# Second attention stage: normalisation of the turned output moved from the Vector engine to GpSimd, with a ScalarE copy out of PSUM and new semaphores

A Trainium2 kernel in raw Bass, reviewed for correctness before it was run.

## The reference

~~~python
import numpy as np
import jax
import jax.numpy as jnp
def _softmax(x, axis=-1):
    return jax.nn.softmax(x, axis=axis)
def _gelu(x):
    return jax.nn.gelu(x, approximate=True)
def _silu(x):
    return jax.nn.silu(x)
def _sigmoid(x):
    return jax.nn.sigmoid(x)
def _layernorm(x, axis=-1, eps=1e-05):
    m = jnp.mean(x, axis=axis, keepdims=True)
    v = jnp.var(x, axis=axis, keepdims=True)
    return (x - m) / jnp.sqrt(v + eps)
def _scatter_add(tgt, idx, src, axis=0):
    return tgt.at[idx].add(src)
def _segment_sum(src, seg, n):
    return jax.ops.segment_sum(src, seg, n)
kernel_name = 'mk_conv_attn_hybrid_d2_conv_nhwc768_r4_7e7bc7'
def setup_inputs(seed: int=0):
    np.random.seed(seed)
    _w = jnp.asarray
    def _rec_inputs():
        import jax
        import jax.numpy as jnp
        _gk = jax.random.key(seed)
        x = -0.0001538 + 1 * jax.random.normal(jax.random.fold_in(_gk, 1), (8, 32, 32, 192), jnp.float32)
        return x
    x = _rec_inputs()
    def _L0_conv_setup():
        import jax, jax.numpy as jnp
        import numpy as np
        NUM_HEADS = 12
        def _rel_pos_table(size, rel_pos):
            coords = jnp.arange(size)[:, None] - jnp.arange(size)[None, :] + (size - 1)
            return rel_pos[coords]
        key = jax.random.key(seed)
        ks = jax.random.split(key, 5)
        B, H, W, C = (8, 32, 32, 192)
        hd = C // NUM_HEADS
        x = jax.random.normal(ks[0], (B, H, W, C), dtype=jnp.float32)
        qkv_w = jax.random.normal(ks[1], (C, 3 * C), dtype=jnp.float32) * 0.02
        qkv_b = jnp.zeros((3 * C,), dtype=jnp.float32)
        proj_w = jax.random.normal(ks[2], (C, C), dtype=jnp.float32) * 0.02
        proj_b = jnp.zeros((C,), dtype=jnp.float32)
        rel_pos_h = jax.random.normal(ks[3], (2 * H - 1, hd), dtype=jnp.float32) * 0.02
        rel_pos_w = jax.random.normal(ks[4], (2 * W - 1, hd), dtype=jnp.float32) * 0.02
        return {'x': x, 'qkv_w': qkv_w, 'qkv_b': qkv_b, 'proj_w': proj_w, 'proj_b': proj_b, 'rel_pos_h': rel_pos_h, 'rel_pos_w': rel_pos_w}
    _L0_conv_all = _L0_conv_setup()
    _L0_conv_in = {k: v for k, v in _L0_conv_all.items() if k in ('qkv_w', 'qkv_b', 'proj_w', 'proj_b', 'rel_pos_h', 'rel_pos_w')}
    del _L0_conv_all
    def _L1_attn_setup():
        import jax, jax.numpy as jnp
        import numpy as np
        HIDDEN = 192
        HEADS = 12
        HEAD_DIM = HIDDEN // HEADS
        NORM = float(np.sqrt(HIDDEN))
        key = jax.random.key(seed)
        ks = jax.random.split(key, 7)
        B, S, H = (8, 256, HIDDEN)
        scale = 0.02
        return {'hidden_states': jax.random.normal(ks[0], (B, S, H), dtype=jnp.float32), 'Wq': jax.random.normal(ks[1], (H, H), dtype=jnp.float32) * scale, 'bq': jax.random.normal(ks[2], (H,), dtype=jnp.float32) * scale, 'Wk': jax.random.normal(ks[3], (H, H), dtype=jnp.float32) * scale, 'bk': jax.random.normal(ks[4], (H,), dtype=jnp.float32) * scale, 'Wv': jax.random.normal(ks[5], (H, H), dtype=jnp.float32) * scale, 'bv': jax.random.normal(ks[6], (H,), dtype=jnp.float32) * scale}
    _L1_attn_all = _L1_attn_setup()
    _L1_attn_in = {k: v for k, v in _L1_attn_all.items() if k in ('Wq', 'bq', 'Wk', 'bk', 'Wv', 'bv')}
    del _L1_attn_all
    def _L1_ffn_setup():
        import jax, jax.numpy as jnp
        import numpy as np
        E, D, H = (16, 192, 192)
        B, N = (32, 197)
        key = jax.random.key(seed)
        ks = jax.random.split(key, 7)
        s = 0.02
        return {'x': jax.random.normal(ks[0], (B, N, D), dtype=jnp.float32), 'W1': jax.random.normal(ks[1], (E, H, D), dtype=jnp.float32) * s, 'b1': jax.random.normal(ks[2], (E, H), dtype=jnp.float32) * s, 'W2': jax.random.normal(ks[3], (E, D, H), dtype=jnp.float32) * s, 'b2': jax.random.normal(ks[4], (E, D), dtype=jnp.float32) * s, 'Wg': jax.random.normal(ks[5], (E, D), dtype=jnp.float32) * s, 'bg': jnp.zeros((E,), dtype=jnp.float32)}
    _L1_ffn_all = _L1_ffn_setup()
    _L1_ffn_in = {k: v for k, v in _L1_ffn_all.items() if k in ('W1', 'b1', 'W2', 'b2', 'Wg', 'bg')}
    del _L1_ffn_all
    return {'x': x, 'L0_conv_qkv_w': _L0_conv_in['qkv_w'], 'L0_conv_qkv_b': _L0_conv_in['qkv_b'], 'L0_conv_proj_w': _L0_conv_in['proj_w'], 'L0_conv_proj_b': _L0_conv_in['proj_b'], 'L0_conv_rel_pos_h': _L0_conv_in['rel_pos_h'], 'L0_conv_rel_pos_w': _L0_conv_in['rel_pos_w'], 'L1_attn_Wq': _L1_attn_in['Wq'], 'L1_attn_bq': _L1_attn_in['bq'], 'L1_attn_Wk': _L1_attn_in['Wk'], 'L1_attn_bk': _L1_attn_in['bk'], 'L1_attn_Wv': _L1_attn_in['Wv'], 'L1_attn_bv': _L1_attn_in['bv'], 'L1_ffn_W1': _L1_ffn_in['W1'], 'L1_ffn_b1': _L1_ffn_in['b1'], 'L1_ffn_W2': _L1_ffn_in['W2'], 'L1_ffn_b2': _L1_ffn_in['b2'], 'L1_ffn_Wg': _L1_ffn_in['Wg'], 'L1_ffn_bg': _L1_ffn_in['bg']}
def reference(x, L0_conv_qkv_w, L0_conv_qkv_b, L0_conv_proj_w, L0_conv_proj_b, L0_conv_rel_pos_h, L0_conv_rel_pos_w, L1_attn_Wq, L1_attn_bq, L1_attn_Wk, L1_attn_bk, L1_attn_Wv, L1_attn_bv, L1_ffn_W1, L1_ffn_b1, L1_ffn_W2, L1_ffn_b2, L1_ffn_Wg, L1_ffn_bg):
    import jax
    import jax.numpy as jnp
    def _L0_conv_ref(x, qkv_w, qkv_b, proj_w, proj_b, rel_pos_h, rel_pos_w):
        import jax, jax.numpy as jnp
        import numpy as np
        NUM_HEADS = 12
        def _rel_pos_table(size, rel_pos):
            coords = jnp.arange(size)[:, None] - jnp.arange(size)[None, :] + (size - 1)
            return rel_pos[coords]
        B, H, W, C = x.shape
        nh = NUM_HEADS
        hd = C // nh
        scale = hd ** (-0.5)
        L = H * W
        qkv = x.reshape(B, L, C) @ qkv_w + qkv_b
        qkv = qkv.reshape(B, L, 3, nh, hd).transpose(2, 0, 3, 1, 4)
        q, k, v = (qkv[0], qkv[1], qkv[2])
        attn = jnp.einsum('bhqd,bhkd->bhqk', q * scale, k)
        Rh = _rel_pos_table(H, rel_pos_h)
        Rw = _rel_pos_table(W, rel_pos_w)
        rq = q.reshape(B, nh, H, W, hd)
        rel_h = jnp.einsum('bnhwd,hkd->bnhwk', rq, Rh)
        rel_w = jnp.einsum('bnhwd,wkd->bnhwk', rq, Rw)
        attn = (attn.reshape(B, nh, H, W, H, W) + rel_h[..., :, None] + rel_w[..., None, :]).reshape(B, nh, L, L)
        attn = jax.nn.softmax(attn, axis=-1)
        out = jnp.einsum('bhqk,bhkd->bhqd', attn, v)
        out = out.reshape(B, nh, H, W, hd).transpose(0, 2, 3, 1, 4).reshape(B, H, W, C)
        return out @ proj_w + proj_b
    def _L1_attn_ref(hidden_states, Wq, bq, Wk, bk, Wv, bv):
        import jax, jax.numpy as jnp
        import numpy as np
        HIDDEN = 192
        HEADS = 12
        HEAD_DIM = HIDDEN // HEADS
        NORM = float(np.sqrt(HIDDEN))
        B, S, H = hidden_states.shape
        def heads(x):
            return x.reshape(B, S, HEADS, HEAD_DIM).transpose(0, 2, 1, 3)
        q = heads(hidden_states @ Wq + bq)
        k = heads(hidden_states @ Wk + bk)
        v = heads(hidden_states @ Wv + bv)
        scores = jnp.einsum('bhqd,bhkd->bhqk', q, k) / NORM
        probs = jax.nn.softmax(scores, axis=-1)
        ctx = jnp.einsum('bhqk,bhkd->bhqd', probs, v)
        return ctx.transpose(0, 2, 1, 3).reshape(B, S, H)
    def _L1_ffn_ref(x, W1, b1, W2, b2, Wg, bg):
        import jax, jax.numpy as jnp
        import numpy as np
        E, D, H = (16, 192, 192)
        B, N = (32, 197)
        Bx, Nx, Dx = x.shape
        t = x.reshape(-1, Dx)
        logits = t @ Wg.T + bg
        idx = jnp.argmax(logits, axis=-1)
        out = jnp.zeros_like(t)
        for e in range(W1.shape[0]):
            mask = (idx == e).astype(t.dtype)[:, None]
            h = jax.nn.gelu(t @ W1[e].T + b1[e], approximate=False)
            y = h @ W2[e].T + b2[e]
            out = out + mask * y
        return out.reshape(Bx, Nx, Dx)
    def _gn(v, G=32, eps=1e-05):
        B_, H_, W_, C_ = v.shape
        g = v.reshape(B_, H_, W_, G, C_ // G)
        m = jnp.mean(g, axis=(1, 2, 4), keepdims=True)
        s = jnp.var(g, axis=(1, 2, 4), keepdims=True)
        return ((g - m) / jnp.sqrt(s + eps)).reshape(v.shape)
    def _ln_c(v, eps=1e-06):
        m = jnp.mean(v, axis=-1, keepdims=True)
        s = jnp.var(v, axis=-1, keepdims=True)
        return (v - m) / jnp.sqrt(s + eps)
    def _ln_t(v, eps=1e-05):
        m = jnp.mean(v, axis=-1, keepdims=True)
        s = jnp.var(v, axis=-1, keepdims=True)
        return (v - m) / jnp.sqrt(s + eps)
    def _to_tokens(v):
        B_, H_, W_, C_ = v.shape
        return v.reshape(B_, H_ * W_, C_)
    def _from_tokens(t, like):
        return t.reshape(like.shape)
    x = x + _L0_conv_ref(_gn(x), L0_conv_qkv_w, L0_conv_qkv_b, L0_conv_proj_w, L0_conv_proj_b, L0_conv_rel_pos_h, L0_conv_rel_pos_w)
    t = _to_tokens(x)
    t = t + _L1_attn_ref(_ln_t(t), L1_attn_Wq, L1_attn_bq, L1_attn_Wk, L1_attn_bk, L1_attn_Wv, L1_attn_bv)
    t = t + _L1_ffn_ref(_ln_t(t), L1_ffn_W1, L1_ffn_b1, L1_ffn_W2, L1_ffn_b2, L1_ffn_Wg, L1_ffn_bg)
    x = _from_tokens(t, x)
    return x
_drawn_inputs = setup_inputs
def setup_inputs(seed=0):
    import zlib
    import numpy as np
    out = dict(_drawn_inputs(seed))
    spreads = {'L0_conv_qkv_b': (0.0, 0.1), 'L0_conv_proj_b': (0.0, 0.1), 'L1_ffn_bg': (0.0, 0.1)}
    factors = {'L0_conv_qkv_w': 8.0,
     'L0_conv_rel_pos_h': 8.0,
     'L0_conv_rel_pos_w': 8.0,
     'L1_attn_Wq': 8.0,
     'L1_attn_bq': 64.0,
     'L1_attn_Wk': 8.0,
     'L1_attn_bk': 64.0,
     'L1_ffn_b1': 8.0,
     'L1_ffn_b2': 2.785,
     'L1_attn_bv': 2.683}
    for name, (base, spread) in spreads.items():
        noise = np.random.default_rng([zlib.crc32(name.encode()), seed]).standard_normal(out[name].shape)
        drawn = base * np.exp(spread * noise) if base else spread * noise
        out[name] = jnp.asarray(drawn.astype(out[name].dtype))
    for name, factor in factors.items():
        out[name] = (out[name] * factor).astype(out[name].dtype)
    return out
~~~

## The kernel before

This version passed the check below.

Parts that the change does not touch are left out, as marked.

~~~python
from contextlib import ExitStack
import concourse.bass as bass
import numpy as np
from concourse import mybir
F32 = mybir.dt.float32
F16 = mybir.dt.float16
I32 = mybir.dt.int32
ALU = mybir.AluOpType
ACT = mybir.ActivationFunctionType
AX = mybir.AxisListType
P = 128
B, HI, WI, C = 8, 32, 32, 192
L = HI * WI
T = B * L
NH, HD = 12, 16
GH = 4
NG = NH // GH
STEPS = B * NG
CC = C // 2
KT = L // P
QH = L // 512
VW = 2 * HD
REL = HI + WI
PAIR = 2 * L
ROUNDS = T // PAIR
NCH = 3
GROUPS = 32
MAXSCALE = 64.0
E_N = 16
# ... lines 30 to 34 left out
def attention(nc, name, rel, scale, QK, RL, RLH, VN, OD, onehot_dram, head, early=None):
    QR = (3 if rel else 4) * HD
    R = QR + (2 * WI if rel else 0)
    RH = R + 1
    KR = RH + (8 if rel else 0)
    NA = 2 if rel else 1
    MR = 64
    BLK = QH * KT
    UNITS = GH * KT
    HALVES = 2 * UNITS
    PER_BLK = HALVES // BLK
    MAXBLK = BLK - 3
    EARLY = PER_BLK * (BLK - MAXBLK)
    ITERS = STEPS // 2
    with ExitStack() as ctx:
        def sb(n, shape, dt):
            return ctx.enter_context(nc.sbuf_tensor(f"{name}_{n}", shape, dt))
        def sem(n):
            return ctx.enter_context(nc.semaphore(f"{name}_{n}"))
        if rel:
            A = [[sb(f"qrows{i}_{c}", [KR, GH, L], F16) for c in range(NA)] for i in range(2)]
            K = [sb(f"krows{i}", [KR, GH, L], F16) for i in range(2)]
            AM = [head.AM, [sb(f"qmax1_{h}", [P, 2, L], F16) for h in range(2)]]
        else:
            A = [[sb(f"qrows{i}", [KR, GH, L], F16)] for i in range(2)]
            K = [sb(f"krows{i}", [KR, GH, L], F16) for i in range(2)]
            AM = [head.AM, [sb("qmax1", [P, 2, L], F16)] * 2]
        KM = [head.KM, sb("kmax1", [P, 2, L], F16)]
        V = [sb(f"v{i}", [P, KT, GH, VW], F32) for i in range(2)]
        PT = sb("probs", [P, 2, GH, 512], F32)
        MX = [head.MX, sb("halfmax1", [P, UNITS, 2], F32)]
        MC, MT, ident = head.MC, head.MT, head.ident
        OT = sb("outT", [P, QH, 512], F32)
        RC = sb("recip", [P, 4 * GH, 1], F32)
        OS = sb("out", [P, QH, 4 * GH, HD], F32)
        psS = ctx.enter_context(nc.psum_tensor(f"{name}_psS", [P, 4, 512], F32))
        psR = ctx.enter_context(nc.psum_tensor(f"{name}_psR", [P, 3, 512], F32))
        psO = ctx.enter_context(nc.psum_tensor(f"{name}_psO", [P, 512], F32))
# ... lines 73 to 89 left out
        TERMS = ((0, 0), (0, 1), (1, 0)) if rel else ((0, 0), (0, 1), (1, 0), (1, 1))
        NLOAD = ((NA + 1) * 3 + NA * 3 + 2) if rel else 2 * 4 + 2
        NLOADM = 2 * (2 + 2 + 3) if rel else 2 * 2 * 4
        NROW = NA
        CONSTS = 16 * 2 * (11 if rel else 1)
        NREL = 6
        SCORES, PVS, HALFS = 2 * BLK, BLK, QH
# ... lines 97 to 110 left out
        FIRST = [("max", j, 0) for j in range(HALVES)] + [("rows",)] + [("max", j, 1) for j in range(EARLY)]
        PROLOGUE = len(FIRST)
# ... lines 113 to 121 left out
        JOBS_FIRST, N_FIRST = number(True, False)
        JOBS, N_BODY = number(False, False)
        JOBS_LAST, _ = number(False, True)
        BASE0 = PROLOGUE
        BASE1 = PROLOGUE + N_FIRST
        def base_of(i):
            return BASE1 + (i - 1) * N_BODY
        def slot_of(n):
# ... lines 130 to 133 left out
        SHIFT = (1 - (BASE1 - 1)) % 3
# ... lines 135 to 151 left out
        def _(pool):
# ... lines 153 to 204 left out
            for blk in range(12, BLK):
                load(0, 0, blk)
            pool.wait_ge(ring_free, HALVES + 4)
            def step(s, u, last):
                for blk in range(BLK):
# ... lines 210 to 219 left out
        def _(sp):
            def row_of_maxima(buf, free):
                sp.wait_ge(ring_free, free)
                for c in range(NA):
                    sp.dma_start(A[buf][c][R:R + 1, :, :].rearrange("o h (t q) -> o (h t) q", q=P), MT[:, :])\
                      .then_inc(mrow, 16)
            def rel_rows(s, buf, blk):
# ... lines 227 to 229 left out
                sp.dma_start(A[buf][c][RH:RH + 8, :, cols],
                             RLH[s, kt].rearrange("i (k h) t -> (i k) h t", h=GH)[:, :, cols]).then_inc(relrow[c], 16)
            def store(s, qh, base, n):
                sp.wait_ge(ring_free, base + n + 4)
                sp.dma_start(OD[s][:, 4 * qh:4 * qh + 4, :],
                             OS[:, qh, :, :].rearrange("p (t h) d -> p t (h d)", t=4)).then_inc(stored[qh], 16)
            for qh in range(QH):
                nc.sync.sem_inc(stored[qh], 16)
# ... lines 238 to 259 left out
            def step(i, u, jobs, base, first, last):
# ... lines 261 to 264 left out
                for blk in range(BLK):
# ... lines 266 to 270 left out
                    if early is not None and last and u == 0 and blk == 6:
                        for qh in range(QH):
                            sp.wait_ge(stored[qh], 16 + 16 * 2 * NG)
                    if early is not None and last and u == 0 and blk in range(6, 12):
                        sp.wait_ge(pvdone, s * PVS + blk + 2)
# ... lines 276 to 291 left out
            for qh in range(QH):
                sp.wait_ge(stored[qh], 16 * STEPS + 16)
        @block.tensor
        def _(pe):
            def job(jn, j, base, slot, free, buf, halves, rows):
                pe.wait_ge(ring_free, base + free)
                if j[0] == "max":
                    r, half, p, qt, _ = max_of(j[1])
# ... lines 300 to 306 left out
                else:
                    pe.wait_ge(otc, halves + QH * j[1] + j[2] + 2)
                    for qt in range(4):
                        mm = nc.tensor.transpose(psR[:, slot, P * qt:P * qt + P],
                                                 OT[:, j[2], P * qt:P * qt + P], ident[:, :])
                mm.then_inc(ring_full, 1)
            def scores_pair(buf, kt, qh, pair, n, pairs):
                pe.wait_ge(exped, pairs + n + 1)
# ... lines 315 to 320 left out
            def pv(buf, blk, blks, halves):
# ... lines 322 to 328 left out
                mm.then_inc(pvdone, 1)
            def step(i, u, jobs, base, first, last, slot, free):
                s = 2 * i + u
                blks, halves = s * BLK, s * QH
# ... lines 333 to 377 left out
        def _(act):
            head.wait_projected(act)
            nc.scalar.sem_inc(exped, 2)
            nc.scalar.sem_inc(otc, 1)
            def copy_out(s, qh, before):
                act.wait_ge(pvdone, s * PVS + KT * (qh + 1) + 2)
                if before is not None:
                    act.wait_ge(ring_free, before + 4)
                nc.scalar.copy(OT[:, qh, :], psO[:, :]).then_inc(otc, 1)
            def step(i, u, first, last, before):
                s = 2 * i + u
                for n in range(2 * BLK):
# ... lines 390 to 399 left out
                if last and u == 1:
                    copy_out(s, 1, before(u, 1))
            def before_first(u, qh):
                if u == 0:
                    return None
                return BASE0 + back_number(JOBS_FIRST, 0, 0, 0) if qh == 0 else BASE0 + back_number(JOBS_FIRST, 1, -1, 1)
            def before_in(base, prior, prior_jobs, jobs):
                def f(u, qh):
                    if qh == 0:
# ... lines 409 to 425 left out
        def _(dve):
            nc.vector.sem_inc(pvdone, 2)
            nc.vector.sem_inc(ring_free, 3)
            def job(jn, j, base, slot, buf, steps):
                dve.wait_ge(ring_full, base + jn + 1)
                if j[0] == "max":
                    r, half, p, qt, unit = max_of(j[1])
                    mx = MX[(buf + j[2]) % 2]
                    nc.vector.tensor_reduce(mx[:, unit, half:half + 1], psR[:, slot, :], AX.X, ALU.max)\
                        .then_inc(ring_free, 1)
                    if j[1] == HALVES - 1:
                        dve.wait_ge(ring_free, base + jn + 4)
                        nc.vector.tensor_tensor(MC[:, :], mx[:, :, 0], mx[:, :, 1], ALU.max).then_inc(maxed, 1)
                elif j[0] == "rows":
                    if steps is not None:
                        dve.wait_ge(mrow, steps * (16 * NROW) + 16 * NROW)
                    nc.vector.tensor_scalar(MT[:, :], psR[0:UNITS, slot, 0:P], -1.0 / MAXSCALE, None, ALU.mult)\
                        .then_inc(ring_free, 1)
                else:
                    qh, half = j[2], steps * QH + j[1] * QH + j[2]
                    o = psR[:, slot, :].rearrange("p (x v) -> p x v", v=VW)
                    dve.wait_ge(ring_free, base + jn + 3)
                    nc.vector.reciprocal(RC[:, :, :], o[:, :, HD:HD + 1]).then_inc(recips, 1)
                    dve.wait_ge(recips, half + 1)
                    dve.wait_ge(stored[qh], steps * 16 + (16 * j[1] + 16))
                    nc.vector.tensor_tensor(OS[:, qh, :, :], o[:, :, 0:HD], RC[:, :, :].to_broadcast([P, 4 * GH, HD]),
                                            ALU.mult).then_inc(ring_free, 1)
            for n, j in enumerate(FIRST):
                job(n, j, 0, first_slot(n), 0, None)
            def step(i, u, jobs, base, slot):
                for js in jobs[u]:
                    for jn, j in js:
# ... lines 458 to 465 left out
def attention_pairs(nc, name, scale, QK, VN, OD, onehot_dram, head, early):
    TERMS = ((0, 0), (0, 1), (1, 0))
    R = len(TERMS) * HD
    PAIRS = GH // 2
    BLK = QH * KT
    UNITS = GH * KT
    HALF = PAIRS * 2 * KT // QH
    PER_BLK = QH * HALF // BLK
    NEXT = 5
    AHEAD = NEXT + HALF // PER_BLK
    EARLY = PER_BLK * (BLK - AHEAD)
    TOKENS = 9
    RING = 2
    BANKS = 3
    ITERS = STEPS // 2
    with ExitStack() as ctx:
        def sb(n, shape, dt):
            return ctx.enter_context(nc.sbuf_tensor(f"{name}_{n}", shape, dt))
        def sem(n):
            return ctx.enter_context(nc.semaphore(f"{name}_{n}"))
        A = [head.A, sb("qrows1", [P, PAIRS, L], F16)]
        K = [head.K, sb("krows1", [P, PAIRS, L], F16)]
        V = [sb(f"v{i}", [P, KT, GH, VW], F32) for i in range(2)]
        PT = sb("probs", [P, 2, GH, 512], F32)
        MX = sb("halfmax", [P, UNITS, 2], F32)
        MC = sb("rowmax", [P, UNITS], F32)
        MT = sb("rowmaxT", [UNITS // QH, QH, P], F16)
        ident = sb("ident", [P, P], F32)
        OT = sb("outT", [P, QH, 512], F32)
        RC = sb("recip", [P, 4 * GH, 1], F32)
        OS = sb("out", [P, QH, 4 * GH, HD], F32)
        psR = ctx.enter_context(nc.psum_tensor(f"{name}_psR", [P, RING, 1024], F32))
        psS = ctx.enter_context(nc.psum_tensor(f"{name}_psS", [P, BANKS, 512], F32))
        psO = ctx.enter_context(nc.psum_tensor(f"{name}_psO", [P, 512], F32))
# ... lines 500 to 506 left out
        pvdone = sem("pvdone")
        ring_full = sem("ring_full")
        ring_free = sem("ring_free")
        maxed = sem("maxed")
        otc = sem("otc")
        recips = sem("recips")
        paced = sem("paced")
        stored = [sem(f"stored{i}") for i in range(QH)]
        NLOAD = 16 * 2 * 2 * len(TERMS)
        NROW = 16 * GH
        SCORES, PVS = GH * BLK + QH, BLK
# ... lines 518 to 536 left out
        PROLOGUE = HALF + EARLY
# ... lines 538 to 546 left out
        JOBS_FIRST, N_FIRST = number(True, False)
        JOBS, N_BODY = number(False, False)
        JOBS_LAST, _ = number(False, True)
        BASE0 = PROLOGUE
        BASE1 = PROLOGUE + N_FIRST
        assert N_BODY % RING == 0
        def base_of(i):
            return BASE1 + (i - 1) * N_BODY
        def number_of(jobs, u, job):
            return next(n for a in jobs[u] for n, j in a if j == job)
        def max_of(j):
# ... lines 558 to 565 left out
        def _(pool):
# ... lines 567 to 571 left out
            head.wait_projected(pool)
            for part in range(2):
                load_values(0, 0, part)
            def step(s, u, first):
                for blk in range(BLK):
                    if blk == 0 and not first:
                        pool.wait_ge(scores, s * SCORES + 1)
                        nc.gpsimd.sem_inc(paced, 1)
                        head.load_step(pool, s + 1, A[1 - u], K[1 - u], loaded[1 - u])
                    if blk in (6, 8):
                        pool.wait_ge(pvdone, s * PVS + blk + 2)
                        nc.gpsimd.sem_inc(paced, 1)
                        load_values(s + 1, 1 - u, blk // 2 - 3)
            step(0, 0, True)
            step(1, 1, False)
            with pool.Fori(1, ITERS - 1) as i:
                for u in range(2):
                    step(2 * i + u, u, False)
            step(STEPS - 2, 0, False)
        @block.sync
        def _(sp):
            def row_of_maxima(buf, qh, unit):
                sp.wait_ge(exped, unit + 1)
                for h in range(GH):
                    row, of = 64 * (h // 2) + R, slice(KT // QH * h, KT // QH * h + KT // QH)
                    sp.dma_start(A[buf][row:row + 1, h % 2, 512 * qh:512 * qh + 512].rearrange("o (t q) -> o t q", q=P),
                                 MT[of, qh, :]).then_inc(mrow, 16)
            def store(s, qh, base, n):
                sp.wait_ge(ring_free, base + n + RING + 1)
                sp.dma_start(OD[s][:, 4 * qh:4 * qh + 4, :],
                             OS[:, qh, :, :].rearrange("p (t h) d -> p t (h d)", t=4)).then_inc(stored[qh], 16)
            for qh in range(QH):
                nc.sync.sem_inc(stored[qh], 16)
            for i in range(2):
                for r in range(2):
                    row = 64 * r + R
                    sp.dma_start(K[i][row:row + 1, :, :], onehot_dram[REL:REL + 1, :].rearrange("k (o t) -> k o t", o=1)
                                 .to_broadcast([1, PAIRS, L])).then_inc(const_dma, 16)
            head.wait_projected(sp)
            row_of_maxima(0, 0, 0)
            def step(i, u, jobs, base, first, last):
                s = 2 * i + u
                more = not (last and u == 1)
                for blk in range(BLK):
# ... lines 616 to 625 left out
                    if last and u == 0 and blk == 6:
                        for qh in range(QH):
                            sp.wait_ge(stored[qh], 16 + 16 * 2 * NG)
                    if last and u == 0 and blk in range(6, 12):
                        sp.wait_ge(pvdone, s * PVS + blk + 2)
                        early.attn(sp, OD, blk - 6)
                    if blk == 4 and not (first and u == 0):
                        store(s - 1, 1, base, number_of(jobs, u, ("back", -1, 1)))
                    if blk == KT + 4:
                        store(s, 0, base, number_of(jobs, u, ("back", 0, 0)))
                if not more:
                    store(s, 1, base, number_of(jobs, u, ("back", 0, 1)))
            for u in range(2):
                step(0, u, JOBS_FIRST, BASE0, True, False)
            with sp.Fori(1, ITERS - 1) as i:
                for u in range(2):
                    step(i, u, JOBS, base_of(i), False, False)
            for u in range(2):
                step(ITERS - 1, u, JOBS_LAST, base_of(ITERS - 1), False, True)
            for qh in range(QH):
                sp.wait_ge(stored[qh], 16 * STEPS + 16)
        @block.tensor
        def _(pe):
            def job(n, j, base, slot, buf, halves):
                pe.wait_ge(ring_free, base + n + 1)
                if j[0] == "max":
                    qh, t, pair, kh, _ = max_of(j[1])
# ... lines 653 to 657 left out
                else:
                    pe.wait_ge(otc, halves + QH * j[1] + j[2] + 2)
                    for qt in range(4):
                        mm = nc.tensor.transpose(psR[:, slot, P * qt:P * qt + P],
                                                 OT[:, j[2], P * qt:P * qt + P], ident[:, :])
                mm.then_inc(ring_full, 1)
            def two_scores(s, buf, kt, qh, pair, m, first):
                if not (first and m == 0):
# ... lines 666 to 677 left out
            def pv(s, buf, i, blk, part, end=False):
# ... lines 679 to 689 left out
                if part == 1:
                    mm.then_inc(pvdone, 1)
            def step(i, u, jobs, base, first, last, shift):
                s = 2 * i + u
                end, start = last and u == 1, first and u == 0
# ... lines 695 to 731 left out
            for u in range(2):
                step(0, u, JOBS_FIRST, BASE0, True, False, BASE0)
            with pe.Fori(1, ITERS - 1) as i:
                for u in range(2):
                    step(i, u, JOBS, base_of(i), False, False, BASE1)
            for u in range(2):
                step(ITERS - 1, u, JOBS_LAST, base_of(ITERS - 1), False, True, BASE1)
        @block.scalar
        def _(act):
            head.wait_projected(act)
            nc.scalar.sem_inc(otc, 1)
            def copy_out(s, qh, before):
                act.wait_ge(pvdone, s * PVS + KT * (qh + 1) + 2)
                if before is not None:
                    act.wait_ge(ring_free, before + RING + 1)
                nc.scalar.copy(OT[:, qh, :], psO[:, :]).then_inc(otc, 1)
            def row(half, s, m, done):
                act.wait_ge(scores, s * SCORES + m + 2)
                if done is not None:
                    act.wait_ge(mrow, done)
                nc.scalar.activation(MT[:, half, :], psS[0:UNITS // QH, bank(m), 0:P], ACT.Copy, scale=-1.0 / MAXSCALE).then_inc(exped, 1)
            def step(i, u, first, last, before):
                s = 2 * i + u
                end = last and u == 1
                for blk in range(BLK):
# ... lines 757 to 765 left out
                    if blk == AHEAD and not end:
                        row(0, s, place(blk, GH), s * (QH * NROW) + 2 * NROW)
                    if blk == 0 and not (first and u == 0):
                        copy_out(s - 1, 1, before(u - 1, 1))
                    if blk == KT:
                        copy_out(s, 0, before(u, 0))
                if end:
                    copy_out(s, 1, before(u, 1))
            def before_first(u, qh):
                if u == 0:
                    return None
                return BASE0 + (number_of(JOBS_FIRST, 0, ("back", 0, 0)) if qh == 0 else
                                number_of(JOBS_FIRST, 1, ("back", -1, 1)))
            def before_in(base, prior, prior_jobs, jobs):
                def f(u, qh):
                    if qh == 0:
                        return (base + number_of(jobs, 0, ("back", 0, 0)) if u == 1 else
                                prior + number_of(prior_jobs, 1, ("back", 0, 0)))
                    if u == -1:
                        return prior + number_of(prior_jobs, 1, ("back", -1, 1))
                    return base + number_of(jobs, u, ("back", -1, 1))
                return f
            row(0, 0, -1, None)
            for u in range(2):
                step(0, u, True, False, before_first)
            step_1 = before_in(base_of(1), BASE0, JOBS_FIRST, JOBS)
            for u in range(2):
                step(1, u, False, False, step_1)
            with act.Fori(2, ITERS - 1) as i:
                for u in range(2):
                    step(i, u, False, False, before_in(base_of(i), base_of(i - 1), JOBS, JOBS))
            for u in range(2):
                step(ITERS - 1, u, False, True,
                     before_in(base_of(ITERS - 1), base_of(ITERS - 2), JOBS, JOBS_LAST))
        @block.vector
        def _(dve):
            nc.vector.sem_inc(pvdone, 2)
            nc.vector.sem_inc(ring_free, RING)
            def job(n, j, base, slot, s):
                dve.wait_ge(ring_full, base + n + 1)
                if j[0] == "max":
                    qh, _, _, kh, unit = max_of(j[1])
                    nc.vector.tensor_reduce(MX[:, unit:unit + UNITS // QH // 2 + 1:UNITS // QH // 2, kh], psR[:, slot, :].rearrange("p (r k) -> p r k", r=2),
                                            AX.X, ALU.max).then_inc(ring_free, 1)
                    if j[1] % HALF == HALF - 1:
                        dve.wait_ge(ring_free, base + n + RING + 1)
                        of = slice(UNITS // QH * qh, UNITS // QH * qh + UNITS // QH)
                        nc.vector.tensor_tensor(MC[:, of], MX[:, of, 0], MX[:, of, 1], ALU.max).then_inc(maxed, 1)
                else:
                    qh, half = j[2], s * QH + j[1] * QH + j[2]
                    o = psR[:, slot, 0:512].rearrange("p (x v) -> p x v", v=VW)
                    dve.wait_ge(ring_free, base + n + RING)
                    nc.vector.reciprocal(RC[:, :, :], o[:, :, HD:HD + 1]).then_inc(recips, 1)
                    dve.wait_ge(recips, half + 1)
                    dve.wait_ge(stored[qh], s * 16 + (16 * j[1] + 16))
                    nc.vector.tensor_tensor(OS[:, qh, :, :], o[:, :, 0:HD], RC[:, :, :].to_broadcast([P, 4 * GH, HD]),
                                            ALU.mult).then_inc(ring_free, 1)
            for n in range(PROLOGUE):
                job(n, ("max", n, 0), 0, n % RING, None)
            def step(i, u, jobs, base, shift):
                for blk in jobs[u]:
                    for n, j in blk:
                        job(n, j, base, (n + shift) % RING, 2 * i + u)
            for u in range(2):
                step(0, u, JOBS_FIRST, BASE0, BASE0)
            with dve.Fori(1, ITERS - 1) as i:
                for u in range(2):
# ... lines 833 to 835 left out
def project(nc, name, first, IN, W, CONST, QK, VN, head, RL=None, RLH=None, ON=None, X2=None):
    NT = PAIR // P
    assert NCH == 3
    RX = 8
    EPS = 1e-5
    with ExitStack() as ctx:
        def sb(n, shape, dt=F32):
            return ctx.enter_context(nc.sbuf_tensor(f"{name}_{n}", shape, dt))
        def ps(n, shape):
            return ctx.enter_context(nc.psum_tensor(f"{name}_{n}", shape, F32))
        def sem(n):
            return ctx.enter_context(nc.semaphore(f"{name}_{n}"))
        def stored():
            return [sb(f"half{i}", [P, NCH, PAIR], F16) for i in range(2)], sb("v", [P, NT, NH, VW])
        if not first:
            HL, VT = stored()
            X = sb("x", [P, NT, C])
        XN = sb("xnT", [CC, 2, PAIR])
        QF = sb("qk", [P, NCH, PAIR])
        if first:
            X = sb("xT", [CC, 2, PAIR])
        else:
            O = sb("attn", [P, NT, C])
            XM = sb("xm", [P, NT, C])
        WQK = sb("wqk", [CC, 2, 2 * C])
        WV = sb("wv", [CC, 2, C])
        BV2 = sb("bv", [P, 2 * C])
        if first:
            RT = sb("relT", [P, 2, 2 * HI - 1, GH])
            RTS = [sb(f"relThalf{i}", [P, 2, 2 * HI - 1, GH], F16) for i in range(2)]
        if first:
            HL, VT = stored()
        BQK = sb("bqk", [P, NCH])
        SC = sb("sc", [P, NCH])
# ... lines 870 to 872 left out
        PROJ = [psV[:, 0, :], psV[:, 1, :], psR[:, 0, :], psR[:, 1, :]]
# ... lines 874 to 887 left out
        if first:
            G = sb("groupmean", [CC, CC])
            ST = sb("stats", [CC, 4, 2, 6])
            MV = sb("meanvar", [CC, 4, 2])
            D = sb("between", [CC, 4])
            D2 = sb("spread", [CC, 4])
            GM = sb("gmean", [CC, 4])
            VE = sb("variance", [CC, 4])
            HALF = sb("half", [CC, 4])
            RS = sb("rstd", [CC, 4])
            split = sem("split")
            RH = [[sb(f"rel{g}_{i}", [P, 2, PAIR], F16) for i in range(2)] for g in range(NG)]
            Q2 = sb("lastQueries", [P, 2, PAIR], F16)
            q2 = sem("q2")
            XS = range(0, HI, RX)
            BANKS = ([(g, hw, x0, 64 * g) for hw in range(2) for x0 in XS for g in range(2)] +
                     [(2, hw, x0, 64 * hw) for x0 in XS for hw in range(2)])
            dchain = sem("dchain")
            DC = 7
# ... lines 907 to 911 left out
            NR = NG * 2 * (HI // RX)
        else:
            OTs = sb("attnT", [CC, 2, 2, P])
            WP = sb("wproj", [CC, 2, C])
            BP = sb("bproj", [P, C])
            ST = sb("stats", [P, NT, 6])
            MV = sb("meanvar", [P, NT, 2])
            VE = sb("variance", [P, NT])
            HALF = sb("half", [P, NT])
            RS = sb("rstd", [P, NT])
# ... lines 922 to 933 left out
        LAG = 12
        PIECES = 4 if first else NT
        NW = 16 * (6 + (1 if first else 2))
# ... lines 937 to 1029 left out
        def _(pool):
# ... lines 1031 to 1036 left out
            with pool.Fori(0, ROUNDS) as j:
# ... lines 1038 to 1044 left out
                else:
# ... lines 1046 to 1057 left out
                    nc.gpsimd.tensor_tensor(X[:, :, :], X[:, :, :], BP[:, :].rearrange("p (o c) -> p o c", o=1)
                                            .to_broadcast([P, NT, C]), ALU.add).then_inc(xb, 1)
                    for q in range(NT // 4):
                        pool.wait_ge(st, j * (3 * NT // 4) + (3 * q + 3))
# ... lines 1062 to 1069 left out
        def _(pe):
# ... lines 1071 to 1073 left out
            def group_mean(n, j, src):
                pe.wait_ge(dchain, j * DC + (2, 6)[n])
                nc.tensor.matmul(psR[0:CC, n, 0:4], G[:, :], src, start=True, stop=True).then_inc(gps, 1)
            def turn_attn(i, j):
                if i == 0:
# ... lines 1079 to 1174 left out
        def _(act):
            nc.scalar.sem_inc(qf, 2)
            act.wait_ge(wload, NW)
            if first:
                act.wait_ge(tload, 16 * 2 * GH * 2)
                nc.scalar.copy(RTS[0][:, :, :, :], RT[:, :, :, :]).then_inc(split, 1)
            if not first:
                nc.scalar.sem_inc(ots, 2)
# ... lines 1183 to 1224 left out
        def _(dve):
# ... lines 1226 to 1258 left out
            def group_norm(j):
                dve.wait_ge(rsq, j + 1)
                dve.wait_ge(vt, j * (NT // 2) + 2)
                for k in range(4):
                    c, b = k % 2, k // 2
                    nc.vector.tensor_scalar(XN[:, c, b * L:b * L + L], X[:, c, b * L:b * L + L], GM[:, k:k + 1],
                                            RS[:, k:k + 1], ALU.subtract, ALU.mult).then_inc(xnorm, 1)
            def residual_and_norm(j):
                dve.wait_ge(xb, j + 1)
                for q in range(NT // 4 + 1):
# ... lines 1269 to 1286 left out
                    if q > 0:
                        dve.wait_ge(rsq, j * (NT // 4) + q)
                        for t in range(4 * q - 4, 4 * q):
                            nc.vector.tensor_scalar(XM[:, t, :], X[:, t, :], MV[:, t, 0:1], RS[:, t:t + 1],
                                                    ALU.subtract, ALU.mult).then_inc(xm, 1)
            def low_half(j, m, tokens=slice(0, PAIR)):
                dve.wait_ge(hi, j * NCH + m + 1)
# ... lines 1294 to 1349 left out
CAP = T
NTILE = T // P + E_N
LIST = E_N * CAP + NTILE * P
CM = C + 2
EMPTY = 1 << 20
def route(nc, name, early, ON, WG, BG, X3, SLOTS, TR, IXA):
    NT = PAIR // P
    EPS = 1e-5
    with ExitStack() as ctx:
        def sb(n, shape, dt=F32):
            return ctx.enter_context(nc.sbuf_tensor(f"{name}_{n}", shape, dt))
        def ps(n, shape):
            return ctx.enter_context(nc.psum_tensor(f"{name}_{n}", shape, F32))
        def sem(n):
            return ctx.enter_context(nc.semaphore(f"{name}_{n}"))
        XR = early.X
        Os = [early.O, sb("attn", [P, 2, NG, KT, GH * HD])]
        XT = sb("xT", [CC, 2, PAIR])
        ST = sb("stats", [P, NT, 6])
        MV = sb("meanvar", [P, NT, 2])
        VE = sb("variance", [P, NT, 1])
        HALF = sb("half", [P, NT, 1])
        WGs = sb("wg", [CC, 2, E_N])
        BGs = sb("bg", [P, E_N])
        WS = sb("wgSums", [P, E_N])
        MS = sb("meanPart", [P, NT, E_N])
        LG = sb("logits", [P, NT, E_N])
        LM = sb("top", [P, NT, 1])
        EQ = sb("isTop", [P, NT, E_N])
        OH = sb("chosen", [P, NT, E_N])
        PRE = [sb(f"chosenUpTo{i}", [P, NT, E_N]) for i in range(2)]
        RUN = sb("chosenBefore", [P, E_N])
        DESC = sb("descending", [P, NT, E_N])
        EB = sb("expertBase", [P, NT, E_N])
        PW = sb("place", [P, NT, E_N])
        PO = sb("placeOf", [P, NT, 1])
        POI = sb("placeOfInt", [P, ROUNDS, NT], I32)
        IDF = sb("tokenIds", [P, ROUNDS * NT])
        IDI = sb("tokenIdsInt", [P, ROUNDS * NT], I32)
        TRI = sb("before", [P, P])
        ONE = sb("ones", [P, P])
        ident = sb("ident", [P, P])
        FILL = sb("empty", [P, LIST // P], I32)
        NTe = sb("tilesOf", [E_N, 1])
        NTi = sb("tilesOfInt", [E_N, 1], I32)
        NTB = sb("tilesOfWide", [E_N, P])
        UPTO = sb("upto", [E_N, E_N])
        END = sb("tileEnds", [P, E_N])
        GE = sb("past", [P, E_N])
        GEE = sb("pastEnds", [P, E_N])
        JP = sb("tileNumber", [P, 1])
        TL = sb("tileList", [P, 1])
        START = sb("tileStart", [P, 1])
        BASE = sb("tileBase", [P, 1])
        ROW = sb("slotRow", [P, 1], I32)
        SL = sb("slotsOfTile", [NTILE, P], I32)
        SLF = sb("slotsOfTileF", [NTILE, P])
# ... lines 1407 to 1428 left out
        NPRE = NT.bit_length() - 1
        CH = 16 + NPRE
        NM = 4
        NMADE = 12
# ... lines 1433 to 1436 left out
        def _(sp):
# ... lines 1438 to 1442 left out
            sp.dma_start(WGs[:], WG.rearrange("(c p) n -> p c n", p=CC)).then_inc(wload, 16)
            sp.dma_start(BGs[:, :], BG.rearrange("(o n) -> o n", o=1).to_broadcast([P, E_N])).then_inc(wload, 16)
            load_attn(1)
            sp.wait_ge(made, NMADE)
# ... lines 1447 to 1556 left out
        def _(dve):
            dve.wait_ge(made, NMADE)
            dve.wait_ge(early.xl, early.XDONE)
            nc.vector.tensor_copy(IDI[:, :], IDF[:, :]).then_inc(ids, 1)
            def normalise(r):
                X, at = XR[:, tiles(r), :], r * NM
                dve.wait_ge(oload[r % 2], r // 2 * 96 + 96)
# ... lines 1564 to 1580 left out
            def choose(r):
# ... lines 1582 to 1586 left out
                X = XR[:, tiles(r), :]
# ... lines 1588 to 1653 left out
def experts(nc, name, X3, W, wl, WDONE, TLs, IXA, OUT):
    UN = NTILE
    NB = 10
    LAG = NB - 2
    assert UN % NB == 0
    with ExitStack() as ctx:
        def sb(n, shape, dt=F32):
            return ctx.enter_context(nc.sbuf_tensor(f"{name}_{n}", shape, dt))
        def ps(n, shape):
            return ctx.enter_context(nc.psum_tensor(f"{name}_{n}", shape, F32))
        def sem(n):
            return ctx.enter_context(nc.semaphore(f"{name}_{n}"))
        WA, WB = W
        IX = sb("slots", [P, UN], I32)
        XG = sb("x", [P, NB, CM])
        XM = sb("xm", [P, 2, C])
        XT = sb("xmT", [CC + 1, 2, 2, P])
        H = sb("h", [P, 2, C])
        HT = sb("hT", [CC + 1, 2, 2, P])
        Y = sb("y", [P, NB, C])
# ... lines 1674 to 1767 left out
        def _(act):
# ... lines 1769 to 1772 left out
            def to_sbuf(dst, src, done):
                nc.scalar.copy(dst[0:CC], src[0:CC, 0:2 * P].rearrange("p (c t) -> p c t", c=2)).then_inc(done, 1)
            for i in range(1):
                n = i * UN
# ... lines 1777 to 1791 left out
        def _(dve):
# ... lines 1793 to 1796 left out
            for i in range(1):
                n = i * UN
                for k in range(UN + 4):
                    if k < UN:
# ... lines 1801 to 1803 left out
                        nc.vector.tensor_scalar(XM[:, p, :], XG[:, q, 0:C], XG[:, q, C:C + 1], XG[:, q, C + 1:CM],
                                                ALU.subtract, ALU.mult).then_inc(xm, 1)
                    if k >= 4:
                        m = k - 4
# ... lines 1808 to 1811 left out
class Head:
    def __init__(self, nc, ctx, name, rel, QK, RL, RLH, onehot):
        def sb(n, shape, dt):
            return ctx.enter_context(nc.sbuf_tensor(f"{name}_{n}", shape, dt))
        def sem(n):
            return ctx.enter_context(nc.semaphore(f"{name}_{n}"))
# ... lines 1818 to 1877 left out
class Early:
    per = 6
    XDONE = 16 * (STEPS // 2 - 1)
    WDONE = 16 * 6
    def __init__(self, nc, ctx, X2, weights):
        self.X = ctx.enter_context(nc.sbuf_tensor("f_x", [P, T // P, CM], F32))
        self.W = [ctx.enter_context(nc.sbuf_tensor(f"f_w{i}", [CC + 1, 2, E_N, C], F32)) for i in (1, 2)]
        self.O = ctx.enter_context(nc.sbuf_tensor("f_attn", [P, 2, NG, KT, GH * HD], F32))
        self.xl = ctx.enter_context(nc.semaphore("f_xl"))
        self.ol = ctx.enter_context(nc.semaphore("f_ol"))
        self.wl = ctx.enter_context(nc.semaphore("f_wl"))
# ... lines 1889 to 1900 left out
def hybrid_block(nc, a, out):
    def dram(n, shape, dt=F32):
        return nc.dram_tensor(n, shape, dt, kind=DRAM_KIND).ap()
# ... lines 1904 to 1913 left out
    SLOTS = dram("slots", (LIST, 1), I32)
# ... lines 1915 to 1921 left out
    with ExitStack() as ctx:
        head = Head(nc, ctx, "h2", False, QK2, None, None, a["onehot"])
        project(nc, "p2", False, a["x"], {"wqk": a["a_wqk"], "bqk": a["a_bqk"], "wv": a["a_wv"], "bv": a["a_bv"],
                                          "proj_w": a["proj_w"], "proj_b": a["proj_b"]}, const, QK2, VN2, head,
                ON=O1, X2=X2)
        early = Early(nc, ctx, X2, ((a["w1"], a["b1"]), (a["w2"], a["b2"])))
        TR = ctx.enter_context(nc.sbuf_tensor("f_tileExpert", [1, P], I32))
        IXA = ctx.enter_context(nc.sbuf_tensor("f_slotsAll", [P, NTILE], I32))
# ... lines 1930 to 1932 left out
DRAM_KIND = "Internal"
# ... lines 1934 to 1945 left out
def kernel(**inputs):
# ... lines 1947 to 1966 left out
    for name, a in given.items():
        a = np.ascontiguousarray(a)
        arrays[f"in_{name}"] = a
        aps[name] = nc.dram_tensor(f"in_{name}", a.shape, mybir.dt.from_np(a.dtype), kind="ExternalInput").ap()
    out = nc.dram_tensor("out_0", (T, C), F32, kind="ExternalOutput").ap()
# ... lines 1972 to 1975 left out
~~~

## The change

The change takes work off the Vector engine in `attention_pairs`. ScalarE copies each transposed output half from the `psR` ring into a new SBUF tile `OB`. The Vector engine then only frees the ring slot and takes the reciprocals, and GpSimd multiplies and writes `OS`. Two semaphores, `turned` and `normed`, chain the three engines, and `normed` also triggers the output store. ScalarE's wait on `ring_full` replaces its old wait on `ring_free` before it reuses `OT`.

~~~diff
--- before.py
+++ after.py
@@ -491,8 +491,9 @@
         MC = sb("rowmax", [P, UNITS], F32)
         MT = sb("rowmaxT", [UNITS // QH, QH, P], F16)
         ident = sb("ident", [P, P], F32)
         OT = sb("outT", [P, QH, 512], F32)
+        OB = sb("outTurned", [P, 4 * GH, VW], F32)
         RC = sb("recip", [P, 4 * GH, 1], F32)
         OS = sb("out", [P, QH, 4 * GH, HD], F32)
         psR = ctx.enter_context(nc.psum_tensor(f"{name}_psR", [P, RING, 1024], F32))
         psS = ctx.enter_context(nc.psum_tensor(f"{name}_psS", [P, BANKS, 512], F32))
@@ -509,8 +510,10 @@
         ring_free = sem("ring_free")
         maxed = sem("maxed")
         otc = sem("otc")
         recips = sem("recips")
+        turned = sem("turned")
+        normed = sem("normed")
         paced = sem("paced")
         stored = [sem(f"stored{i}") for i in range(QH)]
         NLOAD = 16 * 2 * 2 * len(TERMS)
         NROW = 16 * GH
@@ -571,34 +574,45 @@
             head.load_step(pool, 1, A[1], K[1], loaded[1])
             head.wait_projected(pool)
             for part in range(2):
                 load_values(0, 0, part)
-            def step(s, u, first):
+            def normalise(steps, qh):
+                pool.wait_ge(recips, steps * QH + qh + 1)
+                pool.wait_ge(stored[qh], steps * 16 + 16)
+                nc.gpsimd.tensor_tensor(OS[:, qh, :, :], OB[:, :, 0:HD], RC[:, :, :].to_broadcast([P, 4 * GH, HD]),
+                                        ALU.mult).then_inc(normed, 1)
+            def step(s, u, first, last):
                 for blk in range(BLK):
-                    if blk == 0 and not first:
+                    if blk == 0 and not (first or last):
                         pool.wait_ge(scores, s * SCORES + 1)
                         nc.gpsimd.sem_inc(paced, 1)
                         head.load_step(pool, s + 1, A[1 - u], K[1 - u], loaded[1 - u])
-                    if blk in (6, 8):
+                    if blk == 4 and not first:
+                        normalise(s - 1, 1)
+                    if blk == KT + 4:
+                        normalise(s, 0)
+                    if blk in (6, 8) and not last:
                         pool.wait_ge(pvdone, s * PVS + blk + 2)
                         nc.gpsimd.sem_inc(paced, 1)
                         load_values(s + 1, 1 - u, blk // 2 - 3)
-            step(0, 0, True)
-            step(1, 1, False)
+            step(0, 0, True, False)
+            step(1, 1, False, False)
             with pool.Fori(1, ITERS - 1) as i:
                 for u in range(2):
-                    step(2 * i + u, u, False)
-            step(STEPS - 2, 0, False)
+                    step(2 * i + u, u, False, False)
+            step(STEPS - 2, 0, False, False)
+            step(STEPS - 1, 1, False, True)
+            normalise(STEPS - 1, 1)
         @block.sync
         def _(sp):
             def row_of_maxima(buf, qh, unit):
                 sp.wait_ge(exped, unit + 1)
                 for h in range(GH):
                     row, of = 64 * (h // 2) + R, slice(KT // QH * h, KT // QH * h + KT // QH)
                     sp.dma_start(A[buf][row:row + 1, h % 2, 512 * qh:512 * qh + 512].rearrange("o (t q) -> o t q", q=P),
                                  MT[of, qh, :]).then_inc(mrow, 16)
-            def store(s, qh, base, n):
-                sp.wait_ge(ring_free, base + n + RING + 1)
+            def store(s, qh):
+                sp.wait_ge(normed, s * QH + qh + 1)
                 sp.dma_start(OD[s][:, 4 * qh:4 * qh + 4, :],
                              OS[:, qh, :, :].rearrange("p (t h) d -> p t (h d)", t=4)).then_inc(stored[qh], 16)
             for qh in range(QH):
                 nc.sync.sem_inc(stored[qh], 16)
@@ -629,13 +643,13 @@
                     if last and u == 0 and blk in range(6, 12):
                         sp.wait_ge(pvdone, s * PVS + blk + 2)
                         early.attn(sp, OD, blk - 6)
                     if blk == 4 and not (first and u == 0):
-                        store(s - 1, 1, base, number_of(jobs, u, ("back", -1, 1)))
+                        store(s - 1, 1)
                     if blk == KT + 4:
-                        store(s, 0, base, number_of(jobs, u, ("back", 0, 0)))
+                        store(s, 0)
                 if not more:
-                    store(s, 1, base, number_of(jobs, u, ("back", 0, 1)))
+                    store(s, 1)
             for u in range(2):
                 step(0, u, JOBS_FIRST, BASE0, True, False)
             with sp.Fori(1, ITERS - 1) as i:
                 for u in range(2):
@@ -739,19 +753,21 @@
         @block.scalar
         def _(act):
             head.wait_projected(act)
             nc.scalar.sem_inc(otc, 1)
-            def copy_out(s, qh, before):
+            def copy_out(s, qh):
                 act.wait_ge(pvdone, s * PVS + KT * (qh + 1) + 2)
-                if before is not None:
-                    act.wait_ge(ring_free, before + RING + 1)
                 nc.scalar.copy(OT[:, qh, :], psO[:, :]).then_inc(otc, 1)
+            def copy_turned(half, n, base, shift):
+                act.wait_ge(ring_full, base + n + 1)
+                act.wait_ge(normed, half)
+                nc.scalar.copy(OB[:, :, :].rearrange("p x v -> p (x v)"), psR[:, (n + shift) % RING, 0:512]).then_inc(turned, 1)
             def row(half, s, m, done):
                 act.wait_ge(scores, s * SCORES + m + 2)
                 if done is not None:
                     act.wait_ge(mrow, done)
                 nc.scalar.activation(MT[:, half, :], psS[0:UNITS // QH, bank(m), 0:P], ACT.Copy, scale=-1.0 / MAXSCALE).then_inc(exped, 1)
-            def step(i, u, first, last, before):
+            def step(i, u, jobs, base, first, last, shift):
                 s = 2 * i + u
                 end = last and u == 1
                 for blk in range(BLK):
                     for o in range(GH):
@@ -765,62 +781,46 @@
                         row(1, s, place(blk, GH), s * (QH * NROW) + NROW)
                     if blk == AHEAD and not end:
                         row(0, s, place(blk, GH), s * (QH * NROW) + 2 * NROW)
                     if blk == 0 and not (first and u == 0):
-                        copy_out(s - 1, 1, before(u - 1, 1))
+                        copy_out(s - 1, 1)
                     if blk == KT:
-                        copy_out(s, 0, before(u, 0))
+                        copy_out(s, 0)
+                    for n, j in jobs[u][blk]:
+                        if j[0] == "back":
+                            copy_turned(s * QH + j[1] * QH + j[2], n, base, shift)
                 if end:
-                    copy_out(s, 1, before(u, 1))
-            def before_first(u, qh):
-                if u == 0:
-                    return None
-                return BASE0 + (number_of(JOBS_FIRST, 0, ("back", 0, 0)) if qh == 0 else
-                                number_of(JOBS_FIRST, 1, ("back", -1, 1)))
-            def before_in(base, prior, prior_jobs, jobs):
-                def f(u, qh):
-                    if qh == 0:
-                        return (base + number_of(jobs, 0, ("back", 0, 0)) if u == 1 else
-                                prior + number_of(prior_jobs, 1, ("back", 0, 0)))
-                    if u == -1:
-                        return prior + number_of(prior_jobs, 1, ("back", -1, 1))
-                    return base + number_of(jobs, u, ("back", -1, 1))
-                return f
+                    copy_out(s, 1)
+                    for n, j in jobs[u][BLK]:
+                        copy_turned(s * QH + j[1] * QH + j[2], n, base, shift)
             row(0, 0, -1, None)
             for u in range(2):
-                step(0, u, True, False, before_first)
-            step_1 = before_in(base_of(1), BASE0, JOBS_FIRST, JOBS)
+                step(0, u, JOBS_FIRST, BASE0, True, False, BASE0)
+            with act.Fori(1, ITERS - 1) as i:
+                for u in range(2):
+                    step(i, u, JOBS, base_of(i), False, False, BASE1)
             for u in range(2):
-                step(1, u, False, False, step_1)
-            with act.Fori(2, ITERS - 1) as i:
-                for u in range(2):
-                    step(i, u, False, False, before_in(base_of(i), base_of(i - 1), JOBS, JOBS))
-            for u in range(2):
-                step(ITERS - 1, u, False, True,
-                     before_in(base_of(ITERS - 1), base_of(ITERS - 2), JOBS, JOBS_LAST))
+                step(ITERS - 1, u, JOBS_LAST, base_of(ITERS - 1), False, True, BASE1)
         @block.vector
         def _(dve):
             nc.vector.sem_inc(pvdone, 2)
             nc.vector.sem_inc(ring_free, RING)
             def job(n, j, base, slot, s):
-                dve.wait_ge(ring_full, base + n + 1)
                 if j[0] == "max":
+                    dve.wait_ge(ring_full, base + n + 1)
                     qh, _, _, kh, unit = max_of(j[1])
                     nc.vector.tensor_reduce(MX[:, unit:unit + UNITS // QH // 2 + 1:UNITS // QH // 2, kh], psR[:, slot, :].rearrange("p (r k) -> p r k", r=2),
                                             AX.X, ALU.max).then_inc(ring_free, 1)
                     if j[1] % HALF == HALF - 1:
                         dve.wait_ge(ring_free, base + n + RING + 1)
                         of = slice(UNITS // QH * qh, UNITS // QH * qh + UNITS // QH)
                         nc.vector.tensor_tensor(MC[:, of], MX[:, of, 0], MX[:, of, 1], ALU.max).then_inc(maxed, 1)
                 else:
-                    qh, half = j[2], s * QH + j[1] * QH + j[2]
-                    o = psR[:, slot, 0:512].rearrange("p (x v) -> p x v", v=VW)
-                    dve.wait_ge(ring_free, base + n + RING)
-                    nc.vector.reciprocal(RC[:, :, :], o[:, :, HD:HD + 1]).then_inc(recips, 1)
-                    dve.wait_ge(recips, half + 1)
-                    dve.wait_ge(stored[qh], s * 16 + (16 * j[1] + 16))
-                    nc.vector.tensor_tensor(OS[:, qh, :, :], o[:, :, 0:HD], RC[:, :, :].to_broadcast([P, 4 * GH, HD]),
-                                            ALU.mult).then_inc(ring_free, 1)
+                    half = s * QH + j[1] * QH + j[2]
+                    dve.wait_ge(normed, half)
+                    dve.wait_ge(turned, half + 1)
+                    nc.vector.sem_inc(ring_free, 1)
+                    nc.vector.reciprocal(RC[:, :, :], OB[:, :, HD:HD + 1]).then_inc(recips, 1)
             for n in range(PROLOGUE):
                 job(n, ("max", n, 0), 0, n % RING, None)
             def step(i, u, jobs, base, shift):
                 for blk in jobs[u]:
~~~

## The check

The check is the build for the chip, then a run in the instruction-level simulator with its race detector on. The run must end, and the outputs must be finite and agree with the reference within bounds. The ways it can end:

A. it passes
B. a data race: two accesses to the same memory (SBUF, PSUM or DRAM) that nothing orders, a PSUM bank conflict among them
C. a semaphore race: a wait that different increments can meet, or an increment or clear that is not ordered with a wait and can change what the wait sees
D. deadlock or hang: instructions wait on each other for ever, whether the build finds the cycle, the simulator stops, or the run times out
E. NaN or inf turns up in an output or on the way
F. wrong values: finite, but they differ from the reference by more than the check allows
G. a read of memory that was never written or still holds another tile's data, or an access out of bounds
H. the build refuses the kernel: no space, an operand or instruction that the hardware rules do not allow, or a check of the builder such as low-precision accumulation
I. the chip stops the program with an error

## The review, before the run

**OB.** ACT writes it, and DVE (column HD) and Pool (columns 0:HD) read it. `act.wait_ge(normed, half)` means Pool finished half-1. Pool itself waited `recips >= half`, so the DVE read is covered too. Safe.

**RC.** DVE writes it after `dve.wait_ge(normed, half)`. Pool reads it after `recips >= half + 1`. Safe.

**OS and the stores.** Pool waits `stored[qh] >= steps*16+16`: 16 from the initial increment plus 16 per earlier store. The store waits `normed >= s*QH+qh+1`. Pool's order is (0,0), (0,1), (1,0) … (23,0), (23,1), which matches the numbering. The steps are 0, 1, the loop over 2..21, 22, then 23 with `last`, so all 48 halves occur once.

**OT.** The old `before` wait is gone. Each `copy_turned` waits for that half's transposes through `ring_full`, and ACT passes it before the next `copy_out` to the same `qh`. Safe.

**Slots on ACT.** `(n + shift) % RING` uses BASE0 for the first steps and BASE1 afterwards, the same shifts PE and DVE receive. The tail uses `jobs[u][BLK]`.

**Space and operands.** OB costs 2 KiB per partition; by rough count the stage holds about 160 KiB. PSUM is unchanged at 8 banks. GpSimd touches only SBUF. The arithmetic is the same fp32 multiply.

**Deadlock.** ACT now waits for a PE ring job after the exponentials of a block, and DVE waits for ACT. PE job N+2 therefore waits for ACT. That closes a cycle only if PE issues N+2 before the scores ACT needs in the same block. PE's step body is not shown, so some risk remains. Pool's and SP's places at blocks 4 and 12 fit the back jobs.

**ring_free deserves the least trust.** Let N = base + n be the global job number. The semaphore starts at RING = 2, and PE's `pe.wait_ge(ring_free, base + n + 1)` needs jobs 0..N-2 freed. Until now every increment after the initial one was the completion of a Vector datapath instruction, and those retire in order. A back job now increments with `nc.vector.sem_inc(ring_free, 1)`, a bare semaphore operation.

The Trainium skill's PSUM page says sequencer-only instructions wait for earlier instructions to be dispatched, not completed. Such an increment is therefore no completion signal for the work before it.

The instruction before it on DVE is normally the `tensor_reduce` of max job N-1. With PER_BLK = 2 there are maxima in every block of every step but the last, and the MC step that waits for its own reduce comes only every 16 maxima. The waits ahead of the increment do not cover that reduce:
- `normed >= half` concerns the previous half.
- `turned >= half + 1` leads back through ACT and `ring_full` to PE job N, which needed only `ring_free >= N+1`, that is, jobs up to N-2.

The old code had `dve.wait_ge(ring_free, base + n + RING)` here, which is exactly "job N-1 done". The change deletes it.

So with jobs 0..N-2 freed, `ring_free` is N+1. Either the reduce of job N-1 or the bare increment for job N can raise it to N+2. PE's wait for job N+1 is `ring_free >= N+2`, and it writes slot (N+1)%2, the slot job N-1's reduce reads. If the bare increment arrives first, PE overwrites PSUM under the reduce.

Timing normally hides this. Four fp32 transposes plus a 512-column ACT copy take longer than a 1024-column reduce. A detector working on order rather than time would still object. This kernel already needs semaphores between dependent instructions on one engine, as in the old `dve.wait_ge(recips, half + 1)`. The natural complaint is a wait that two unordered increments can meet. If the tool reports memory first, it would be a race on `psR`. If the simulator retires `sem_inc` in engine order, the version passes.

Chances: A 31%, B 13%, C 43%, D 8%, E 1%, F 1%, G 1%, H 2%, I 0%.

Forecast: C

## The result

The version failed with a semaphore race.

~~~text
SemaphoreRace: DVE (I-14462) increments semaphore 187:a2_ring_free from 46 to 47 and is not ordered after PE (I-10676)'s wait for it >= 46, which can be met by DVE (I-14459) (incremented it to 46) and also by this update: on hardware the wait may pass after either.
~~~

## The repair

A later version passed the same check. Against the failing version:

~~~diff
--- before.py
+++ after.py
@@ -812,18 +812,19 @@
                                             AX.X, ALU.max).then_inc(ring_free, 1)
                     if j[1] % HALF == HALF - 1:
                         dve.wait_ge(ring_free, base + n + RING + 1)
                         of = slice(UNITS // QH * qh, UNITS // QH * qh + UNITS // QH)
                         nc.vector.tensor_tensor(MC[:, of], MX[:, of, 0], MX[:, of, 1], ALU.max).then_inc(maxed, 1)
                 else:
                     half = s * QH + j[1] * QH + j[2]
                     dve.wait_ge(normed, half)
                     dve.wait_ge(turned, half + 1)
+                    dve.wait_ge(ring_free, base + n + RING)
                     nc.vector.sem_inc(ring_free, 1)
                     nc.vector.reciprocal(RC[:, :, :], OB[:, :, HD:HD + 1]).then_inc(recips, 1)
             for n in range(PROLOGUE):
                 job(n, ("max", n, 0), 0, n % RING, None)
             def step(i, u, jobs, base, shift):
                 for blk in jobs[u]:
                     for n, j in blk:
                         job(n, j, base, (n + shift) % RING, 2 * i + u)
             for u in range(2):
~~~

## Why

The fault is in the Vector engine's back branch. The change frees the ring slot there with a bare `nc.vector.sem_inc(ring_free, 1)` and deletes `dve.wait_ge(ring_free, base + n + RING)`.

Write N for the global job number `base + n`. `ring_free` starts at RING = 2, and each job adds one. The step from 45 to 46 therefore belongs to job 43 and the step from 46 to 47 to job 44. PE waits `pe.wait_ge(ring_free, base + n + 1)`, so its wait for 46 is the one before job 45. In the first steps the slot is N % 2, so job 45 writes the slot that job 43 used.

The message names I-14459 for the increment to 46 and I-14462 for the increment to 47. A back job issues two waits and then the `sem_inc`. This fits I-14459 as the `tensor_reduce` of job 43 and I-14462 as the bare increment of job 44. The job list is left out above, so this is an inference from the spacing.

The two waits ahead of the increment do not cover job 43:
- `dve.wait_ge(normed, half)` concerns an earlier output half.
- `dve.wait_ge(turned, half + 1)` leads through ACT's `act.wait_ge(ring_full, base + n + 1)` to PE's job 44. That job needed only `ring_free >= 45`, which means jobs 0 to 42 were freed.

With the count at 45, either increment can make it 46. If the bare one comes first, PE can start job 45 while the reduce of job 43 may still be reading the slot. That is the message: the wait "can be met by" I-14459 "and also by this update".

The bare increment is what matters. Two max jobs in a row, except after the maximum that ends a half, also increment `ring_free` with no wait between them that covers the first: the `ring_full` wait of max job N reaches back only to jobs up to N-2. The version before passed with that. The checker thus accepted successive completions of Vector instructions but not a semaphore operation after one whose completion no wait covered. The Trainium skill's PSUM page gives the same distinction: a semaphore operation runs on the sequencer, which waits only for earlier instructions to be dispatched.

The repair is one line, `dve.wait_ge(ring_free, base + n + RING)`, placed before the `sem_inc`. For job 44 it waits for 46, which cannot be reached until job 43's reduce has completed. The bare increment then only takes 46 to 47 and can no longer satisfy PE's wait for 46. This is a cure, because the slot really is protected. The wait cannot stall on itself, since it needs only jobs up to N-1.

`OB`, `RC`, `normed`, the store's new wait and the removal of `before` have nothing to do with the fault. All stand unchanged in the version that passed.

The evidence does not settle whether a memory race on `psR` would have been reported next, or whether the values in the failing run were right.

## On a chip

It could do harm: the Trainium skill's PSUM page says a semaphore operation can fire while an earlier engine instruction is still in flight, and that a PE write meeting a Vector read in one bank and quadrant raises PSUM_COLLISION with wrong data. The early increment still has to follow PE's transposes and ACT's copy for the back job, so the reduce may usually have finished by then. No run on a chip is shown.

## The review in hindsight

The review named the cause and the letter. The deciding step was to number the jobs globally and ask which of them the two remaining waits cover: "that is, jobs up to N-2". It then set the deleted wait beside that gap: "which is exactly "job N-1 done"". With N = 44 its figures N+1 and N+2 are 45 and 46, and 46 is the value PE waits for in the message. The deleted wait is the line the repair puts back.

One step was weaker. "Four fp32 transposes plus a 512-column ACT copy take longer than a 1024-column reduce" was stated without figures, and nothing shown measures it. The forecast did not rest on it.

The review left open that the simulator "retires `sem_inc` in engine order". Nothing printed before the run settled that. The review had already noted that every earlier increment after the initial one was the completion of a Vector datapath instruction, so the kind of increment was the new element.

## What to carry to other kernels

When a semaphore increment moves from an engine instruction to a bare semaphore operation, it stops being a completion signal for work ahead of it on that engine that no wait or drain covers. For every counting semaphore, take the waits just before such an increment and work out which earlier increments they prove. If the previous one is the completion of an engine instruction and no wait or drain proves it, a consumer's wait can be met by the wrong increment. When a wait is deleted together with the work it guarded, check whether it also kept the increments in order.
